# A change to a kernel

A Trainium2 kernel in raw Bass. Each change is traced through the code before it is run; then its result is given, and at the end why.

## The inputs

From the reference program:

~~~python
kernel_name = 'mk_xattn_ffn_d2_seqx_r2_418c9f'
~~~

The reference program's inputs, by name, type and shape:

~~~text
x: float32 [8, 100, 512]
ctx_1024: float32 [8, 722, 512]
L0_xattn_q_w: float32 [512, 512]
L0_xattn_q_b: float32 [512]
L0_xattn_k_w: float32 [512, 512]
L0_xattn_k_b: float32 [512]
L0_xattn_v_w: float32 [512, 512]
L0_xattn_v_b: float32 [512]
L0_xattn_o_w: float32 [512, 512]
L0_xattn_o_b: float32 [512]
L0_ffn_gamma: float32 [512]
L0_ffn_beta: float32 [512]
L0_ffn_Wg: float32 [8, 512]
L0_ffn_bg: float32 [8]
L0_ffn_W1: float32 [8, 2048, 512]
L0_ffn_b1: float32 [8, 2048]
L0_ffn_W2: float32 [8, 512, 2048]
L0_ffn_b2: float32 [8, 512]
L1_xattn_ln_g: float32 [512]
L1_xattn_ln_b: float32 [512]
L1_xattn_Wq: float32 [512, 1024]
L1_xattn_Wkv: float32 [512, 2048]
L1_xattn_Wm: float32 [512, 1024]
L1_xattn_Wo: float32 [1024, 512]
L1_xattn_bo: float32 [512]
L1_ffn_w_router: float32 [8, 512]
L1_ffn_w_gate: float32 [8, 1024, 512]
L1_ffn_w_up: float32 [8, 1024, 512]
L1_ffn_w_down: float32 [8, 512, 1024]
L1_ffn_ln_gamma: float32 [512]
L1_ffn_ln_beta: float32 [512]
~~~

## The kernel

This version passes the check below. Parts that the changes do not touch are left out, as marked.

~~~python
from contextlib import ExitStack
import numpy as np
import concourse.bass as bass
from concourse import mybir
F32 = mybir.dt.float32
F32R = mybir.dt.float32r
I32 = mybir.dt.int32
U32 = mybir.dt.uint32
ALU = mybir.AluOpType
ACT = mybir.ActivationFunctionType
AX = mybir.AxisListType.X
B, T, D, S = 8, 100, 512, 722
DC = D // 128
# ... lines 14 to 18 left out
H1, HD1 = 16, 64
INNER = H1 * HD1
IC = INNER // 128
KEYS = T + S
MB = [(T + 128 * i, min(128, KEYS - T - 128 * i)) for i in range(-(-S // 128))]
KB1 = [(0, T)] + MB
# ... lines 25 to 27 left out
    def __init__(self, eng, sem, first=0):
        self.eng, self.sem, self.first, self.n = eng, sem, first, 0
# ... lines 30 to 37 left out
class Core:
    def __init__(self, nc, ctx, a):
        self.nc, self.ctx, self.a, self.sems = nc, ctx, a, []
        self.ps = ctx.enter_context(nc.psum_tensor("banks", [128, 8, 512], F32))
        self.x = self.sb(ctx, "x_res", [T, B, D])
        self.ident = self.sb(ctx, "ident", [128, 128])
        self.nhalf = self.sb(ctx, "nhalf", [T, B])
        self.st = self.sb(ctx, "stats", [T, B, 6])
# ... lines 46 to 51 left out
    def sb(self, ctx, name, shape, dt=F32):
        return ctx.enter_context(self.nc.sbuf_tensor(name, shape, dt))
    def sem(self, name):
        self.sems.append(self.nc.alloc_semaphore(name=name))
        return self.sems[-1]
# ... lines 57 to 60 left out
def after(eng, sem, n):
    if type(n) is not int or n > 0:
        eng.wait_ge(sem, n)
def bc(ap, n):
    return ap.unsqueeze(len(ap.shape)).broadcast_to(list(ap.shape) + [n])
def aggregate(k, own, st, mv, rs, var_ready, some=range(B)):
# ... lines 67 to 77 left out
def at(tile, b):
    return tile[:, bass.ds(b, 1), :].rearrange("p b d -> p (b d)")
def attention_0(k):
    nc, a, ps = k.nc, k.a, k.ps
    with ExitStack() as c:
# ... lines 83 to 88 left out
        wv, wo = ([k.sb(c, f"a0_{n}_{part}", [128, DC, D], F32R) for part in ("hi", "lo")] for n in ("wv", "wo"))
        ctxT = [k.sb(c, f"a0_ctx{u}", [128, DC, T]) for u in range(2)]
# ... lines 91 to 97 left out
        PT = [k.sb(c, f"a0_PT{u}", [T, H0, T]) for u in range(2)]
        yT = [[k.sb(c, f"a0_y{part}{u}", [128, DC, T], F32R) for part in ("hi", "lo")] for u in range(2)]
        st = k.sb(c, "a0_st", [T, B, 6])
# ... lines 101 to 113 left out
        ctx_in = [k.sem(f"a0_ctx_in{u}") for u in range(2)]
# ... lines 115 to 119 left out
        pt, pts = k.sem("a0_pt_done"), k.sem("a0_pts_done")
        own_v = k.sem("a0_dve_own")
# ... lines 122 to 133 left out
        with nc.Block() as block:
# ... lines 135 to 189 left out
                def turn(b, u, first=False):
                    pe.wait_ge(m["xn"], done(b))
                    if not first:
                        pe.wait_ge(pts, 4 * b - 3)
                    for cc in range(DC):
                        mm = nc.tensor.transpose(ps[:, 6, T * cc:T * cc + T],
                                                 xn[u][:, 128 * cc:128 * cc + 128], k.ident[0:T, 0:T])
                    mm.then_inc(m["t"], 1)
# ... lines 198 to 224 left out
                def scores(b, u, part):
                    if part == 0:
                        pe.wait_ge(m["ks"], done(b))
                        pe.wait_ge(m["nm"], b + AHEAD)
                    for g in (2 * part, 2 * part + 1):
                        mm = nc.tensor.matmul(ps[0:T, g, 0:4 * T], qT[u][:, g, :],
                                              kD[u][:, g, :, :].rearrange("p h t -> p (h t)"),
                                              start=True, stop=True)
                    if part == 1:
                        mm.then_inc(m["s"], 1)
# ... lines 235 to 247 left out
                def attended(b, u, last):
                    pe.wait_ge(m["vs"], done(b))
                    if not last:
                        pe.wait_ge(m["ks"], done(b + 1))
                    for g in range(4):
                        pe.wait_ge(pts, 4 * b + g + 3)
                        for h in range(4 * g, 4 * g + 4):
                            mm = nc.tensor.matmul(ps[HD0 * (h % 4):HD0 * (h % 4) + HD0, 4, T * g:T * g + T],
                                                  v[u][:, HD0 * h:HD0 * h + HD0], PT[u][:, h, :],
                                                  start=True, stop=True)
                    mm.then_inc(m["y"], 1)
                def output(b, u, last):
                    pe.wait_ge(m["ys"], done(b))
                    if not last:
                        pe.wait_ge(m["vs"], done(b + 1))
                    pe.wait_ge(wl_done, 2)
                    split_product(yT[u], wo).then_inc(m["o"], 1)
# ... lines 265 to 270 left out
                def step(n, u, last):
                    projections(n, u)
                    turn_probabilities(n - 1, 1 - u, False)
                    scores(n, u, 0)
                    attended(n - 1, 1 - u, False)
                    scores(n, u, 1)
                    if not last:
                        turn(n + 1, 1 - u)
                    output(n - 1, 1 - u, False)
# ... lines 280 to 285 left out
            def _(dve):
# ... lines 287 to 308 left out
                def keys(b, u):
                    dve.wait_ge(m["kk"], done(b))
                    for r in range(4):
                        q = slice(32 * r, 32 * r + 32)
                        ins = nc.vector.tensor_tensor(kD[u][q, :, r, :],
                                                      ps[q, 4, 0:DC * T].rearrange("p (c t) -> p c t", c=DC),
                                                      bc(kb[q, :], T), ALU.add)
                    ins.then_inc(m["ks"], 1)
                def values(b, u):
                    dve.wait_ge(m["v"], done(b))
                    nc.vector.tensor_tensor(v[u][:], ps[0:T, 5, :], vb[:], ALU.add).then_inc(m["vs"], 1)
# ... lines 320 to 332 left out
                def highest(b, u, own, last=False):
                    dve.wait_ge(m["s"], done(b))
                    sc = ps[0:T, 0:4, 0:4 * T].rearrange("p g (h t) -> p g h t", h=4)
# ... lines 336 to 345 left out
                def normalise(b, u, own):
                    dve.wait_ge(m["e"], done(b))
                    own.link(nc.vector.reciprocal(rinv[:], sums[u][:]))
                    nc.vector.tensor_tensor(P[u][:], P[u][:], bc(rinv[:], T), ALU.mult).then_inc(m["p"], 1)
                def add_output(b, own):
                    dve.wait_ge(m["o"], done(b))
                    xb = at(k.x, b)
                    own.link(nc.vector.tensor_tensor(xb, xb, ps[0:T, 5, :], ALU.add))
                    nc.vector.tensor_tensor(xb, xb, ob[:], ALU.add).then_inc(m["os"], 1)
                    dve.wait_ge(m["os"], done(b))
                    nc.vector.bn_stats(at(k.st, b), xb)
# ... lines 357 to 375 left out
                def step(n, u, last):
                    own = Steps(dve, own_v, HEAD + STEP * (n - 1))
                    queries(n, u)
                    normalise(n - 1, 1 - u, own)
                    keys(n, u)
                    values(n, u)
                    if not last:
                        normalise_rows(n + 1, 1 - u)
                        context_low(n + 1, 1 - u)
                    attended_low(n - 1, 1 - u)
                    highest(n, u, own, last)
                    add_output(n - 1, own)
                    assert own.n == STEP
# ... lines 389 to 395 left out
            def _(act):
                act.sem_inc(m["e"], AHEAD)
                act.sem_inc(m["yh"], AHEAD)
                act.sem_inc(m["ch"], AHEAD)
# ... lines 400 to 427 left out
                def step(n, u, last):
                    if not last:
                        context_high(n + 1, 1 - u)
                    copy_turned(n - 1, 1 - u)
                    exponents(n, u)
                over_batches(act.Fori, head, step, copy_turned)
def route(k, layer, rows):
    nc, a, ps = k.nc, k.a, k.ps
    L = f"r{layer}_"
    with ExitStack() as c:
# ... lines 438 to 453 left out
        before = k.sb(c, L + "before", [T, B + 1, E])
# ... lines 455 to 466 left out
        both = k.sem(L + "both_norms")
        own_v, own_p, started = k.sem(L + "dve_own"), k.sem(L + "pool_own"), k.sem(L + "first_passes")
# ... lines 469 to 631 left out
def experts(k, layer, rows_in, s1=None):
    nc, a, ps = k.nc, k.a, k.ps
    L = f"e{layer}_"
    gated = layer == 1
    FG = 2 if gated else 4
    NB = 4 * FG
    ups = ["wgate", "wup"] if gated else ["w1"]
    CH = len(ups) + 1
    OUT = CH - 1
# ... lines 641 to 644 left out
    with ExitStack() as c:
# ... lines 646 to 662 left out
        c_in, x_in, ahead = k.sem(L + "c_in"), k.sem(L + "x_in"), k.sem(L + "ahead")
# ... lines 664 to 677 left out
        with nc.Block() as block:
            @block.sync
            def _(sp):
# ... lines 681 to 689 left out
                def load(j, e, chunks):
                    for g, i in chunks:
                        q = g * CH + i
                        src = a[ups[i] if i < OUT else f"wout{layer}"][bass.ds(e * FG + g, 1)]
# ... lines 694 to 697 left out
                first = expert(0)
# ... lines 699 to 730 left out
            def _(pe):
# ... lines 732 to 735 left out
                def turn(j):
                    pe.wait_ge(x_in, j * 16 + 16)
                    pe.wait_ge(xf_v, j + 1)
                    pe.wait_ge(xf_a, j + 1)
                    for s in range(2):
                        for cc in range(DC):
                            mm = nc.tensor.transpose(ps[:, 6 + s, 128 * cc:128 * cc + 128],
                                                     xs[:, s, 128 * cc:128 * cc + 128], k.ident[:])
                    mm.then_inc(t_done, 1)
                turn(0)
                with pe.Fori(0, n) as j:
                    for kb in range(NB + LAG):
                        if kb < NB:
# ... lines 749 to 752 left out
                            cut = slice(128 * (kb % 4), 128 * (kb % 4) + 128)
                            for i in range(len(ups)):
                                if kb % 4 == 0:
                                    pe.wait_ge(lo_done, Q * j + Q + g * CH + i + 1)
                                bank = 2 * i + kb % 2 if gated else kb % 4
                                wh, wl = hi[g % 2][i], lo[g % 2][i]
                                terms = [(w, x, cc) for cc in range(DC) for w, x in ((wh, xh), (wh, xl), (wl, xh))]
# ... lines 760 to 765 left out
                        if kb >= LAG:
# ... lines 767 to 774 left out
                            for s in range(2):
                                cut = slice(128 * s, 128 * s + 128)
# ... lines 777 to 895 left out
def combine(k, layer):
    nc, a, ps = k.nc, k.a, k.ps
    L = f"c{layer}_"
    EARLY = B - 2
    with ExitStack() as c:
# ... lines 901 to 911 left out
        wt, wc = k.sem(L + "turned"), k.sem(L + "dT_ready")
        dr, added = k.sem(L + "diagonals"), k.sem(L + "added")
        own_v = k.sem(L + "dve_own")
        fin, stored = k.sem(L + "out_ready"), k.sem(L + "stored")
        va, ri = k.sem(L + "variance"), k.sem(L + "rstd")
        with nc.Block() as block:
# ... lines 918 to 955 left out
            def _(dve):
# ... lines 957 to 978 left out
                else:
# ... lines 980 to 982 left out
                    for part in (slice(0, EARLY), slice(EARLY, B)):
# ... lines 984 to 991 left out
                        nc.vector.tensor_scalar(rs[:, part], mv[:, part, 1], EPS, None, ALU.add).then_inc(va, 1)
                    for b in range(B):
                        dve.wait_ge(ri, 1 if b < EARLY else 2)
                        nc.vector.scalar_tensor_tensor(out=k.x[:, b, :], in0=z[:, b, :], scalar=rs[:, b:b + 1],
                                                       in1=k.x[:, b, :], op0=ALU.mult, op1=ALU.add).then_inc(fin, 1)
class Attention1:
    AHEAD = 2
    def __init__(self, k, ctx):
        nc = k.nc
        self.q = nc.dram_tensor("own_q", (B, 128, IC, T), F32, kind="Internal").ap()
        self.kk = nc.dram_tensor("own_k", (B, 128, IC, T), F32, kind="Internal").ap()
        self.v = nc.dram_tensor("own_v", (B, T, INNER), F32, kind="Internal").ap()
        self.wo = k.sb(ctx, "a1_wo", [128, IC, D])
        self.gam = k.sb(ctx, "a1_gam", [128, DC])
# ... lines 1006 to 1012 stand in the diff
    def chunk(a, n):
        w, first = [(a["Wq"], 0), (a["Wkv"], 0), (a["Wkv"], INNER), (a["Wm"], 0)][n // 2]
        first += 512 * (n % 2)
        return w[:, first:first + 512].rearrange("(c p) n -> p c n", p=128)
def project(k, s1):
    nc, a, ps = k.nc, k.a, k.ps
    N = 4 * T
    with ExitStack() as c:
        CHUNKS = 8
        later = [k.sb(c, f"p_raw{n}", [128, DC, 512]) for n in range(4)]
        raw = [s1.ahead(n) if n < s1.AHEAD else later[n % 4][:] for n in range(CHUNKS)]
# ... lines 1024 to 1034 left out
        va, ri, own_v = k.sem("p_variance"), k.sem("p_rstd"), k.sem("p_dve_own")
        xn_r, t_done = k.sem("p_xn_ready"), k.sem("p_transposed")
        xf_v, ctx_in = k.sem("p_xf_dve"), k.sem("p_ctx_in")
# ... lines 1038 to 1040 left out
        pj, st_a, st_v = k.sem("p_projected"), k.sem("p_staged_act"), k.sem("p_staged_dve")
        st_out, st_free = k.sem("p_stored"), k.sem("p_stage_free")
        v_st, v_out = [k.sem(f"p_v_staged{u}") for u in range(2)], [k.sem(f"p_v_stored{u}") for u in range(2)]
        def row_bank(b, cc):
            return 4 + 2 * (b % 2) + cc // 2
        def out_of(t, i, half):
            return t[4 * half:4 * half + 4, :, 4 * i:4 * i + 4, :].rearrange("b p m t -> p b (m t)")
        with nc.Block() as block:
            @block.sync
            def _(sp):
                sp.sem_inc(st_free, 2)
                for n in range(s1.AHEAD, CHUNKS):
# ... lines 1053 to 1062 stand in the diff
                for t, n in ((s1.q, 0), (s1.kk, 1)):
                    for i in range(2):
                        for half in range(2):
                            g = 4 * n + 2 * i + half
                            pool.wait_ge(st_a, 2 * g + 2 + 2)
                            pool.wait_ge(st_v, 2 * g + 2 + 2)
                            pool.dma_start(out_of(t, i, half), stage[half][:].rearrange("p b m t -> p b (m t)"))\
                                .then_inc(st_out, 16)
                            pool.wait_ge(st_out, 16 * (g + 1))
                            pool.sem_inc(st_free, 1)
                for n in range(2):
                    for b in range(B):
                        u = b % 2
                        pool.wait_ge(v_st[u], 4 * n + b // 2 + 1)
                        pool.dma_start(s1.v[b][:, 512 * n:512 * n + 512], vst[u][:]).then_inc(v_out[u], 16)
# ... lines 1078 to 1080 left out
            def _(pe):
                pe.sem_inc(pj, 8)
                def turn(b):
                    pe.wait_ge(xn_r, b + 1)
                    if b >= 2:
                        pe.wait_ge(xf_r, b - 1)
                        pe.wait_ge(xf_v, b - 1)
                    for cc in range(DC):
                        mm = nc.tensor.transpose(ps[:, row_bank(b, cc), T * cc:T * cc + T],
                                                 xn[b % 2][:, 128 * cc:128 * cc + 128], k.ident[0:T, 0:T])
                    mm.then_inc(t_done, 1)
                for b in range(5):
                    turn(b)
                for t in range(2):
                    for i in range(2):
                        pe.wait_ge(lo_done, 2 * t + i + 1)
                        for half in range(2):
                            if t == 0 and i == 0:
                                pe.wait_ge(xl_r, 4 * half + 4)
                            for m in range(4):
                                job = 8 * i + 4 * half + m
                                pe.wait_ge(st_v if m % 2 else st_a, 8 * t + job // 2 + 1)
                                terms = [(w, x, cc) for cc in range(DC)
# ... lines 1104 to 1108 left out
                                mm.then_inc(pj, 1)
                                if t == 0 and job < 3:
                                    turn(5 + job)
                for n in range(2):
                    pe.wait_ge(lo_done, 4 + n + 1)
                    for b in range(B):
# ... lines 1115 to 1118 left out
                        terms = [(x, w, cc) for cc in range(DC)
# ... lines 1120 to 1123 left out
                        mm.then_inc(pj, 1)
            def staged_v(eng, copy, u):
                def run(n):
                    for b in range(u, B, 2):
                        eng.wait_ge(pj, 8 + 32 + 8 * n + b + 1)
                        if 4 * n + b // 2 >= 1:
                            eng.wait_ge(v_out[u], 16 * (4 * n + b // 2))
# ... lines 1131 to 1133 left out
            def _(dve):
# ... lines 1135 to 1157 left out
                for b in range(B):
                    if b >= 2:
                        dve.wait_ge(t_done, b - 1)
                    nc.vector.tensor_scalar(xn[b % 2][:], k.x[:, b, :], mv[:, b, 0:1], rs[:, b:b + 1],
                                            ALU.subtract, ALU.mult).then_inc(xn_r, 1)
# ... lines 1163 to 1169 left out
                for t in range(2):
                    for i in range(2):
                        for half in range(2):
                            dve.wait_ge(st_free, 4 * t + 2 * i + half + 1)
                            for m in (1, 3):
                                job = 8 * i + 4 * half + m
                                dve.wait_ge(pj, 16 * t + job + 8 + 1)
# ... lines 1177 to 1191 left out
            def _(act):
                act.sem_inc(st_a, 2)
                nc.scalar.copy(hi[0][:], raw[0]).then_inc(hi_done, 1)
                for b in range(B):
# ... lines 1196 to 1202 left out
                    nc.scalar.copy(xh[:, :, T * b:T * b + T], xf[:, :, T * b:T * b + T]).then_inc(xh_r, 1)
                def high(n, dst):
                    if n >= s1.AHEAD:
                        act.wait_ge(w_in[n], 16)
                    nc.scalar.copy(dst, raw[n]).then_inc(hi_done, 1)
                for t in range(2):
                    for i in range(2):
                        for half in range(2):
                            act.wait_ge(st_free, 4 * t + 2 * i + half + 1)
                            for m in (0, 2):
                                job = 8 * i + 4 * half + m
                                act.wait_ge(pj, 16 * t + job + 8 + 1)
                                nc.scalar.activation(stage[half][:, :, m, :], ps[:, m, 0:N].rearrange("p (b t) -> p b t", t=T),
                                                     ACT.Identity, scale=scale[t]).then_inc(st_a, 1)
                            if half == 0:
                                if i == 0:
                                    act.wait_ge(pj, 16 * t + 8)
                                    high(2 * t + 1, hi[1][:])
                                else:
                                    act.wait_ge(pj, 16 * t + 16)
                                    high(2 * t + 2, hi[0][:])
                run = staged_v(act, nc.scalar.copy, 0)
                act.wait_ge(pj, 8 + 32)
                high(5, hi[1][:])
                high(6, s1.wm[0][:, :, 0:512])
                run(0)
                high(7, s1.wm[0][:, :, 512:1024])
# ... lines 1230 to 1367 stand in the diff
                            r = slice(HD1 * two, HD1 * two + HD1)
                            mm = nc.tensor.matmul(ps[0:T, 2 * two + f, 0:wide], q[s][r, :],
# ... lines 1370 to 1479 stand in the diff
                    nc.vector.tensor_reduce(nmax[:, h:h + 1], two_banks(2 * two)[0:T, 0:KEYS], AX, ALU.max, negate=True)\
                        .then_inc(nm, 1)
                def normalise(p, m, two):
                    h = 2 * m + two
                    dve.wait_ge(ex, 2 * p + two + 1)
                    nc.vector.reciprocal(rinv[:, h:h + 1], sums[:, h:h + 1]).then_inc(ri, 1)
# ... lines 1486 to 1579 stand in the diff
        def routed(layer, s1=None):
            with ExitStack() as c:
                rows = k.sb(c, f"rows{layer}", [T, B, D])
                route(k, layer, rows)
                k.end_stage()
                experts(k, layer, rows, s1)
                k.end_stage()
        attention_0(k)
        k.end_stage()
        with ExitStack() as shared:
            s1 = Attention1(k, shared)
            routed(0, s1)
            combine(k, 0)
            k.end_stage()
            s1.context_weights(k, shared)
# ... lines 1595 to 1632 left out
~~~

## The check

Each version is built for the chip and then run in the instruction-level simulator with its race detector on. The run must end, and the outputs must be finite and agree with the reference within bounds. A version can fail by a data race, a semaphore race, a deadlock, NaN or inf, wrong values, a read of memory that it has not written, or a refusal by the build. The simulator fills memory that was never written with NaN and refuses most reads of bytes that still belong to an earlier tile.

## Change 1, to the kernel above

~~~diff
--- before.py
+++ after.py
@@ -1006,7 +1006,7 @@
         self.bet = k.sb(ctx, "a1_bet", [128, DC])
     def context_weights(self, k, ctx):
         self.wm = [k.sb(ctx, f"a1_wm{n}", [128, DC, INNER], F32R) for n in range(2)]
-        self.craw = [k.sb(ctx, f"a1_craw{u}", [128, DC, 128]) for u in range(3)]
+        self.craw = [k.sb(ctx, f"a1_craw{u}", [128, S]) for u in range(2)]
     def ahead(self, n):
         return self.wo[:, 4 * n:4 * n + 4, :]
     @staticmethod
@@ -1053,10 +1053,9 @@
                     if n >= s1.AHEAD + 4:
                         sp.wait_ge(lo_done, n - 3)
                     sp.dma_start(raw[n], s1.chunk(a, n)).then_inc(w_in[n], 16)
-                for nb in range(3):
-                    sp.dma_start(s1.craw[nb][:], a["ctxT"][0].rearrange("(c p) s -> p c s", p=128)
-                                 [:, :, 128 * nb:128 * nb + 128]).then_inc(ctx_in, 16)
-                sp.wait_ge(ctx_in, 48)
+                for cc in range(2):
+                    sp.dma_start(s1.craw[cc][:], a["ctxT"][0, 128 * cc:128 * cc + 128, :]).then_inc(ctx_in, 16)
+                sp.wait_ge(ctx_in, 32)
             @block.gpsimd
             def _(pool):
                 root(k, pool, rs[:], va, ri, 1)
@@ -1230,138 +1229,121 @@
                 run(1)
 def attend(k, s1):
     nc, a, ps = k.nc, k.a, k.ps
-    NB = len(MB)
-    NV = 2 * NB
-    ORDER = [(0, 0), (1, 0), (0, 1), (1, 1)] + [(nb, g) for nb in range(2, NB) for g in range(2)]
-    FINAL = [max(n for n in range(NV) if ORDER[n][0] == nb) for nb in range(NB)]
-    MIDDLE = {0: 0, 1: 2, 2: 3, 3: 5, 4: 7, 5: 9, 6: 10, 7: 11}
-    END = {0: 1, 2: 4, 3: 6, 4: 8}
-    def between(m, left):
-        return "output" if m == 1 else "values" if left >= 1 and m in END else "attended"
-    SPLIT = {0: (1, 2), 1: (1, 3), 2: (1, 4), 3: (1, 5), 6: (2, 0), 7: (2, 1)}
+    HALF = [(0, 362), (362, S - 362)]
     WIDE = [(0, 512), (512, KEYS - 512)]
     SLOTS = 4
-    assert KEYS - 512 >= 256 and len(MIDDLE) + len(END) == NV
+    PAIRS = B * IC
+    OUTPUT_AT = 1
+    SPLIT_AT = {1 + cc: cc for cc in range(DC)}
     with ExitStack() as c:
-        craw = s1.craw
-        ch = [k.sb(c, f"a1_ch{u}", [128, DC, 128], F32R) for u in range(3)]
-        cl = [k.sb(c, f"a1_cl{u}", [128, DC, 128], F32R) for u in range(3)]
+        craw = s1.craw + [k.sb(c, f"a1_craw{u}", [128, S]) for u in range(2, DC)]
+        ch = [k.sb(c, f"a1_ch{u}", [128, DC, S], F32R) for u in range(2)]
+        cl = [k.sb(c, f"a1_cl{u}", [128, DC, S], F32R) for u in range(2)]
         q = [k.sb(c, f"a1_q{u}", [128, T]) for u in range(SLOTS)]
         kT = [k.sb(c, f"a1_kT{u}", [128, KEYS]) for u in range(SLOTS)]
-        v = [k.sb(c, f"a1_v{u}", [128, len(KB1), INNER]) for u in range(2)]
+        v = [k.sb(c, f"a1_v{u}", [128, len(KB1), 128]) for u in range(SLOTS)]
         P = [k.sb(c, f"a1_P{u}", [T, KEYS]) for u in range(4)]
         PT = [k.sb(c, f"a1_PT{u}", [128, len(KB1), T]) for u in range(4)]
-        yT = k.sb(c, "a1_yT", [128, IC, T])
+        yT = [k.sb(c, f"a1_yT{u}", [128, IC, T]) for u in range(2)]
         bo = k.sb(c, "a1_bo", [T, D])
         nmax = k.sb(c, "a1_nmax", [T, H1])
         sums = k.sb(c, "a1_sums", [T, H1])
         rinv = k.sb(c, "a1_rinv", [T, H1])
-        craw_in = [k.sem(f"a1_craw_in{u}") for u in range(3)]
+        craw_in = [k.sem(f"a1_craw_in{cc}") for cc in range(DC)]
         ch_done, cl_done = k.sem("a1_ch_done"), k.sem("a1_cl_done")
-        qk_in = [k.sem(f"a1_qk_in{u}") for u in range(SLOTS)]
-        v_in = [k.sem(f"a1_v_in{u}") for u in range(2)]
-        val, val_v, val_a = k.sem("a1_values"), k.sem("a1_values_dve"), k.sem("a1_values_act")
-        tk, k_a, k_v = k.sem("a1_keys_turned"), k.sem("a1_keys_act"), k.sem("a1_keys_dve")
+        qk_in = [k.sem(f"a1_qk_in{s}") for s in range(SLOTS)]
+        v_in = [k.sem(f"a1_v_in{s}") for s in range(SLOTS)]
+        pj, k_a, k_v = k.sem("a1_projected"), k.sem("a1_keys_act"), k.sem("a1_keys_dve")
+        vt, v_done = k.sem("a1_values_turned"), k.sem("a1_values_copied")
         sc, nm, ex = k.sem("a1_scores"), k.sem("a1_max"), k.sem("a1_exp")
         ri, pn, pt = k.sem("a1_rinv"), k.sem("a1_prob"), k.sem("a1_prob_turned")
-        pt_v, pt_a = k.sem("a1_probT_dve"), k.sem("a1_probT_act")
+        pt_a, pt_v = k.sem("a1_probT0_act"), k.sem("a1_probT1_dve")
         yd, ys = k.sem("a1_y"), k.sem("a1_yT_ready")
         o_in = k.sem("a1_o_in")
         od, os_, own_v = k.sem("a1_o"), k.sem("a1_added"), k.sem("a1_dve_own")
         def two_banks(n):
             return ps[:, n:n + 2, :].rearrange("p a n -> p (a n)")
         def over_steps(eng, step):
-            def body(b, u, left):
-                for m in range(2, IC):
-                    step(b, u, m, left)
-                for m in range(2):
-                    step(b + 1, 1 - u, m, left - 1 if left < 2 else 2 if type(b) is not int else B - 2 - b)
-            for m in range(2):
-                step(0, 0, m, 2)
+            def batch(b, u):
+                for m in range(IC):
+                    step(b, u, m)
+            batch(0, 0)
             with eng.Fori(0, (B - 2) // 2) as i:
-                body(2 * i, 0, 2)
-                body(2 * i + 1, 1, 2)
-            body(B - 2, 0, 1)
-            body(B - 1, 1, 0)
+                batch(2 * i + 1, 1)
+                batch(2 * i + 2, 0)
+            batch(B - 1, 1)
         def exists(p):
-            return type(p) is not int or 0 <= p < B * IC
+            return type(p) is not int or 0 <= p < PAIRS
+        def later(b):
+            return type(b) is not int or b < B - 1
         with nc.Block() as block:
             @block.sync
             def _(sp):
-                def context(b, nb):
-                    b, nb = b + nb // NB, nb % NB
-                    if type(b) is int and b >= B:
-                        return
-                    first, size = MB[nb][0] - T, MB[nb][1]
-                    after(sp, cl_done, NB * b + nb - 2)
-                    src = a["ctxT"][bass.ds(b, 1)].rearrange("b (c p) s -> p (b c) s", p=128)
-                    sp.dma_start(craw[nb % 3][:, :, 0:size], src[:, :, first:first + size])\
-                        .then_inc(craw_in[nb % 3], 16)
+                def context(b, cc):
+                    after(sp, cl_done, DC * (b - 1) + cc + 1)
+                    sp.dma_start(craw[cc][:], a["ctxT"][bass.ds(b, 1), 128 * cc:128 * cc + 128, :]
+                                 .rearrange("b p s -> p (b s)")).then_inc(craw_in[cc], 16)
                 def own(b, m):
                     b, m = b + m // IC, m % IC
-                    if not exists(IC * b + m):
+                    p, s = IC * b + m, m % SLOTS
+                    if not exists(p):
                         return
-                    s = m % SLOTS
-                    after(sp, sc, IC * b + m - SLOTS + 1)
+                    after(sp, sc, p - SLOTS + 1)
                     sp.dma_start(q[s][:], s1.q[bass.ds(b, 1), :, m, :].rearrange("b p t -> p (b t)"))\
                         .then_inc(qk_in[s], 16)
                     sp.dma_start(kT[s][:, 0:T], s1.kk[bass.ds(b, 1), :, m, :].rearrange("b p t -> p (b t)"))\
                         .then_inc(qk_in[s], 16)
-                def own_values(b, u):
-                    after(sp, yd, IC * (b - 1))
-                    sp.dma_start(v[u][0:T, 0, :], s1.v[bass.ds(b, 1)].rearrange("b t n -> t (b n)"))\
-                        .then_inc(v_in[u], 16)
-                for u in range(3):
-                    sp.sem_inc(craw_in[u], 16)
+                    after(sp, yd, p - SLOTS + 1)
+                    sp.dma_start(v[s][0:T, 0, :], s1.v[bass.ds(b, 1), :, 128 * m:128 * m + 128]
+                                 .rearrange("b t n -> t (b n)")).then_inc(v_in[s], 16)
+                for cc in range(2):
+                    sp.sem_inc(craw_in[cc], 16)
+                for cc in range(2, DC):
+                    context(0, cc)
                 for m in range(SLOTS - 1):
                     own(0, m)
-                own_values(0, 0)
-                own_values(1, 1)
                 sp.dma_start(s1.wo[:], a["Wo"].rearrange("(c p) n -> p c n", p=128)).then_inc(o_in, 16)
                 sp.dma_start(bo[:], a["bo"].partition_broadcast(T)).then_inc(o_in, 16)
-                for nb in range(3, NB + 4):
-                    context(0, nb)
-                def step(b, u, m, left):
-                    if left >= 0:
-                        own(b, m + SLOTS - 1)
-                    if m in SPLIT and left >= SPLIT[m][0]:
-                        context(b + SPLIT[m][0], SPLIT[m][1] + 2)
-                    if m == 1 and left >= 1 and not (type(b) is int and b == 0):
-                        own_values(b + 1, 1 - u)
+                def step(b, u, m):
+                    own(b, m + SLOTS - 1)
+                    if m in SPLIT_AT and later(b):
+                        context(b + 1, SPLIT_AT[m])
                 over_steps(sp, step)
             @block.tensor
             def _(pe):
-                def values(b, n, bank):
-                    nb, g = ORDER[n]
-                    size = MB[nb][1]
-                    pe.wait_ge(cl_done, NB * b + nb + 1)
-                    terms = [(x, w, cc) for cc in range(DC) for x, w in
-                             ((ch[nb % 3], s1.wm[0]), (ch[nb % 3], s1.wm[1]), (cl[nb % 3], s1.wm[0]))]
-                    for t, (x, w, cc) in enumerate(terms):
-                        mm = nc.tensor.matmul(ps[0:size, bank, :], x[:, cc, 0:size],
-                                              w[:, cc, 512 * g:512 * g + 512],
-                                              start=t == 0, stop=t == len(terms) - 1)
-                    mm.then_inc(val, 1)
-                def values_copied(b, n):
-                    pe.wait_ge(val_v if n % 2 else val_a, NB * b + n // 2 + 1)
-                def values_ahead(b, n):
-                    if n == 0:
-                        values_copied(b, NV - 1)
+                def memory(p, b, u, m, half, first=False):
+                    if half == 0:
+                        after(pe, k_a, p)
                     else:
-                        values_copied(b + 1, n - 1)
-                    if n == FINAL[0] + 1:
-                        pe.wait_ge(os_, b + 1)
-                    values(b + 1, n, 6)
-                def keys(p, m, u):
-                    after(pe, pt_v, 2 * p - 4)
-                    after(pe, pt_a, 2 * p - 4)
+                        after(pe, k_v, p)
+                    start, wide = HALF[half]
+                    for cc in range(DC):
+                        if m == 0 and half == 0:
+                            pe.wait_ge(cl_done, DC * b + cc + 1)
+                        cut = slice(128 * m, 128 * m + 128)
+                        for t, (w, x) in enumerate(((s1.wm[0], ch[u]), (s1.wm[0], cl[u]), (s1.wm[1], ch[u]))):
+                            mm = nc.tensor.matmul(ps[:, 6 + half, 0:wide], w[:, cc, cut], x[:, cc, start:start + wide],
+                                                  start=cc == 0 and t == 0, stop=cc == DC - 1 and t == 2)
+                    mm.then_inc(pj, 1)
+                def memory_ahead(b, u, m, half):
+                    if exists(IC * b + m + 2):
+                        if m + 2 < IC:
+                            memory(IC * b + m + 2, b, u, m + 2, half)
+                        else:
+                            memory(IC * b + m + 2, b + 1, 1 - u, m + 2 - IC, half)
+                def turn_values(p, m):
+                    pe.wait_ge(k_a, p + 1)
+                    pe.wait_ge(k_v, p + 1)
+                    after(pe, pt_v, p - 1)
                     for nb, (first, size) in enumerate(MB):
-                        o = 128 * nb
-                        mm = nc.tensor.transpose(ps[:, 4 + o // 512, o % 512:o % 512 + size],
-                                                 v[u][0:size, 1 + nb, 128 * m:128 * m + 128], k.ident[0:size, 0:size])
-                    mm.then_inc(tk, 1)
-                def scores(p, m):
+                        mm = nc.tensor.transpose(ps[0:size, 4 + nb // 4, 128 * (nb % 4):128 * (nb % 4) + 128],
+                                                 kT[m % SLOTS][:, first:first + size], k.ident[:])
+                    mm.then_inc(vt, 1)
+                def scores(p, b, m):
                     s = m % SLOTS
+                    pe.wait_ge(qk_in[s], 32 * (2 * b + m // SLOTS + 1))
+                    pe.wait_ge(k_a, p + 1)
+                    pe.wait_ge(k_v, p + 1)
                     after(pe, ex, 2 * p)
                     for f, (first, wide) in enumerate(WIDE):
                         for two in range(2):
@@ -1370,110 +1352,80 @@
                                                   kT[s][r, first:first + wide], start=True, stop=True)
                     mm.then_inc(sc, 1)
                 def turn(p, m, two):
-                    h = 2 * p + two
-                    pe.wait_ge(pn, h + 1)
-                    after(pe, pt_v, h)
-                    after(pe, pt_a, h)
+                    pe.wait_ge(pn, 2 * p + two + 1)
+                    if two == 0:
+                        after(pe, v_done, p + 2 if exists(p + 1) else p + 1)
+                    else:
+                        pe.wait_ge(pt_a, p + 1)
                     for n, (first, size) in enumerate(KB1):
                         mm = nc.tensor.transpose(ps[0:size, 4 + n // 5, T * (n % 5):T * (n % 5) + T],
                                                  P[(2 * m + two) % 4][:, first:first + size], k.ident[0:T, 0:T])
                     mm.then_inc(pt, 1)
-                def attended(p, m, u):
-                    pe.wait_ge(pt_v, 2 * p + 2)
-                    pe.wait_ge(pt_a, 2 * p + 2)
-                    pe.wait_ge(ys, p - 1 + 2)
+                def attended(p, b, m):
+                    s = m % SLOTS
+                    pe.wait_ge(pt_a, p + 1)
+                    pe.wait_ge(pt_v, p + 1)
+                    pe.wait_ge(v_done, p + 1)
+                    pe.wait_ge(v_in[s], 16 * (2 * b + m // SLOTS + 1))
+                    after(pe, ys, p - 1)
                     for n, (first, size) in enumerate(KB1):
                         for two in range(2):
-                            h = 2 * m + two
-                            mm = nc.tensor.matmul(ps[64 * two:64 * two + 64, 7, 128 * (m % 2):128 * (m % 2) + T],
-                                                  v[u][0:size, n, HD1 * h:HD1 * h + HD1], PT[h % 4][0:size, n, :],
+                            y = slice(256 + 128 * (m % 2), 256 + 128 * (m % 2) + T)
+                            mm = nc.tensor.matmul(ps[HD1 * two:HD1 * two + HD1, 5, y],
+                                                  v[s][0:size, n, HD1 * two:HD1 * two + HD1],
+                                                  PT[(2 * m + two) % 4][0:size, n, :],
                                                   start=n == 0, stop=n == len(KB1) - 1)
                     mm.then_inc(yd, 1)
-                def step(b, u, m, left):
-                    p = IC * b + m
-                    if left >= 0:
-                        pe.wait_ge(qk_in[m % SLOTS], 32 * (2 * b + m // SLOTS + 1))
-                        pe.wait_ge(k_a, p + 1)
-                        pe.wait_ge(k_v, p + 1)
-                        scores(p, m)
-                    ahead = left >= (1 if m == IC - 1 else 0)
-                    if ahead:
-                        if m == IC - 1:
-                            values_copied(b + 1, NV - 2)
-                            keys(p + 1, 0, 1 - u)
-                        else:
-                            if m + 1 == IC // 2:
-                                values_copied(b, NV - 1)
-                            keys(p + 1, m + 1, u)
-                    what = between(m, left)
-                    def heads():
-                        if exists(p - 2):
-                            if m == 2:
-                                pe.wait_ge(v_in[u], 8 * (b - u) + 16)
-                            attended(p - 2, (m - 2) % IC, u if m >= 2 else 1 - u)
-                    if what != "attended":
-                        heads()
-                    if left >= 1 and m in MIDDLE:
-                        values_ahead(b, MIDDLE[m])
-                    if exists(p - 1):
-                        if ahead:
-                            pe.wait_ge(k_a, p + 2)
-                            pe.wait_ge(k_v, p + 2)
-                        turn(p - 1, (m - 1) % IC, 0)
-                    if what == "attended":
-                        heads()
-                    elif what == "values":
-                        values_ahead(b, END[m])
-                    elif exists(p - 2):
-                        output(b, left)
-                    if exists(p - 1):
-                        turn(p - 1, (m - 1) % IC, 1)
-                def output(b, left):
-                    pe.wait_ge(ys, IC * b + 2)
-                    if left >= 1:
-                        values_copied(b + 1, MIDDLE[1])
-                    elif type(b) is int:
-                        pe.wait_ge(os_, b)
+                def output(b, u):
+                    pe.wait_ge(ys, IC * (b + 1))
+                    if later(b):
+                        pe.wait_ge(k_a, IC * (b + 1) + OUTPUT_AT + 3)
                     for j in range(IC):
-                        mm = nc.tensor.matmul(ps[0:T, 6, :], yT[:, j, :], s1.wo[:, j, :],
+                        mm = nc.tensor.matmul(ps[0:T, 6, :], yT[u][:, j, :], s1.wo[:, j, :],
                                               start=j == 0, stop=j == IC - 1)
                     mm.then_inc(od, 1)
-                for n in range(NV):
-                    if n >= 4:
-                        values_copied(0, n - 4)
-                    values(0, n, n % 4)
-                values_copied(0, NV - 2)
-                values_copied(0, NV - 1)
-                keys(0, 0, 0)
+                def back(b, m):
+                    return (b, m - 1) if m >= 1 else (b - 1, IC - 1)
+                def step(b, u, m):
+                    p = IC * b + m
+                    scores(p, b, m)
+                    prev = exists(p - 1)
+                    if prev:
+                        turn(p - 1, back(b, m)[1], 0)
+                    if m == OUTPUT_AT + 1:
+                        after(pe, os_, b)
+                    memory_ahead(b, u, m, 0)
+                    if prev:
+                        turn(p - 1, back(b, m)[1], 1)
+                    memory_ahead(b, u, m, 1)
+                    if exists(p + 1):
+                        turn_values(p + 1, (m + 1) % IC)
+                    if prev:
+                        attended(p - 1, *back(b, m))
+                    if m == OUTPUT_AT and exists(p - IC):
+                        output(b - 1, 1 - u)
+                for half in range(2):
+                    memory(0, 0, 0, 0, half)
+                for half in range(2):
+                    memory(1, 0, 0, 1, half)
+                turn_values(0, 0)
                 pe.wait_ge(o_in, 32)
                 over_steps(pe, step)
-            def copy_values(eng, copy, done, b, u, n, bank):
-                nb, g = ORDER[n]
-                size = MB[nb][1]
-                eng.wait_ge(val, NV * b + n + 1)
-                copy(v[u][0:size, 1 + nb, 512 * g:512 * g + 512], ps[0:size, bank, :]).then_inc(done, 1)
-            def begin(split, evacuate):
-                for nb in range(3):
-                    split(0, nb)
-                for n in range(NV):
-                    evacuate(0, 0, n, n % 4)
-                    if n in FINAL and FINAL.index(n) + 3 < NB + 2:
-                        split(0, FINAL.index(n) + 3)
+                for two in range(2):
+                    turn(PAIRS - 1, IC - 1, two)
+                attended(PAIRS - 1, B - 1, IC - 1)
+                output(B - 1, 1)
             @block.vector
             def _(dve):
-                dve.sem_inc(os_, 1)
-                def split(b, nb):
-                    b, nb = b + nb // NB, nb % NB
-                    size = MB[nb][1]
-                    dve.wait_ge(ch_done, NB * b + nb + 1)
-                    nc.vector.tensor_tensor(cl[nb % 3][:, :, 0:size], craw[nb % 3][:, :, 0:size],
-                                            ch[nb % 3][:, :, 0:size].bitcast(F32), ALU.subtract).then_inc(cl_done, 1)
-                def evacuate(b, u, n, bank):
-                    if n % 2 == 1:
-                        copy_values(dve, nc.vector.tensor_copy, val_v, b, u, n, bank)
+                def split(b, u, cc):
+                    dve.wait_ge(ch_done, DC * b + cc + 1)
+                    nc.vector.tensor_tensor(cl[u][:, cc, :], craw[cc][:], ch[u][:, cc, :].bitcast(F32), ALU.subtract)\
+                        .then_inc(cl_done, 1)
                 def keys(p, m):
-                    dve.wait_ge(tk, p + 1)
-                    nc.vector.tensor_copy(kT[m % SLOTS][:, T + 512:KEYS], ps[:, 5, 0:S - 512]).then_inc(k_v, 1)
+                    dve.wait_ge(pj, 2 * p + 2)
+                    start, wide = HALF[1]
+                    nc.vector.tensor_copy(kT[m % SLOTS][:, T + start:T + start + wide], ps[:, 7, 0:wide])\
+                        .then_inc(k_v, 1)
                 def highest(p, m, two):
                     h = 2 * m + two
                     dve.wait_ge(sc, p + 1)
@@ -1486,94 +1438,91 @@
                     dve.wait_ge(ri, 2 * p + two + 1)
                     nc.vector.tensor_scalar(P[h % 4][:], P[h % 4][:], rinv[:, h:h + 1], None, ALU.mult)\
                         .then_inc(pn, 1)
-                def turned(p, m, two):
-                    dve.wait_ge(pt, 2 * p + two + 1)
-                    nc.vector.tensor_copy(PT[(2 * m + two) % 4][:, 5:7, :].rearrange("p n t -> p (n t)"),
-                                          ps[:, 5, 0:2 * T]).then_inc(pt_v, 1)
-                def step(b, u, m, left):
+                def turned(p, m):
+                    dve.wait_ge(pt, 2 * p + 2)
+                    to = PT[(2 * m + 1) % 4]
+                    nc.vector.tensor_copy(to[:, 0:5, :].rearrange("p n t -> p (n t)"), ps[:, 4, 0:5 * T])
+                    nc.vector.tensor_copy(to[:, 5:7, :].rearrange("p n t -> p (n t)"), ps[:, 5, 0:2 * T])\
+                        .then_inc(pt_v, 1)
+                def add_output(b):
+                    xb = at(k.x, b)
+                    dve.wait_ge(od, b + 1)
+                    nc.vector.tensor_tensor(xb, xb, ps[0:T, 6, :], ALU.add).then_inc(os_, 1)
+                    dve.wait_ge(os_, b + 1)
+                    nc.vector.tensor_tensor(xb, xb, bo[:], ALU.add).then_inc(own_v, 1)
+                    dve.wait_ge(own_v, b + 1)
+                    nc.vector.bn_stats(at(k.st, b), xb)
+                def step(b, u, m):
                     p = IC * b + m
-                    if left >= 0:
-                        highest(p, m, 0)
-                        highest(p, m, 1)
-                    if left >= (1 if m == IC - 1 else 0):
-                        keys(p + 1, (m + 1) % IC)
-                    if left >= 0:
-                        normalise(p, m, 0)
-                        normalise(p, m, 1)
-                    if left >= 1 and m in MIDDLE:
-                        evacuate(b + 1, 1 - u, MIDDLE[m], 6)
+                    highest(p, m, 0)
+                    highest(p, m, 1)
+                    normalise(p, m, 0)
                     if exists(p - 1):
-                        turned(p - 1, (m - 1) % IC, 0)
-                    if left >= 1 and m in END:
-                        evacuate(b + 1, 1 - u, END[m], 6)
-                    if exists(p - 1):
-                        turned(p - 1, (m - 1) % IC, 1)
-                    if m in SPLIT and left >= SPLIT[m][0]:
-                        split(b + SPLIT[m][0], SPLIT[m][1])
-                    if m == 1 and exists(p - 2):
-                        xb = at(k.x, b - 1)
-                        dve.wait_ge(od, b)
-                        nc.vector.tensor_tensor(xb, xb, ps[0:T, 6, :], ALU.add).then_inc(own_v, 1)
-                        dve.wait_ge(own_v, b)
-                        nc.vector.tensor_tensor(xb, xb, bo[:], ALU.add).then_inc(os_, 1)
-                        dve.wait_ge(os_, b + 1)
-                        nc.vector.bn_stats(at(k.st, b - 1), xb)
-                begin(split, evacuate)
-                keys(0, 0)
+                        turned(p - 1, (m - 1) % IC)
+                    normalise(p, m, 1)
+                    if exists(p + 2):
+                        keys(p + 2, (m + 2) % IC)
+                    if m in SPLIT_AT and later(b):
+                        split(b + 1, 1 - u, SPLIT_AT[m])
+                    if m == OUTPUT_AT and exists(p - IC):
+                        add_output(b - 1)
+                for cc in range(DC):
+                    split(0, 0, cc)
+                for m in range(2):
+                    keys(m, m)
                 over_steps(dve, step)
+                turned(PAIRS - 1, IC - 1)
+                add_output(B - 1)
             @block.scalar
             def _(act):
-                act.sem_inc(ys, 2)
-                def split(b, nb):
-                    b, nb = b + nb // NB, nb % NB
-                    size = MB[nb][1]
-                    act.wait_ge(craw_in[nb % 3], 32 * b + 16 * (nb // 3) + 16)
-                    pb, pn_ = (b, nb - 3) if nb >= 3 else (b - 1, nb + 3)
-                    after(act, val, NV * pb + FINAL[pn_] + 1)
-                    nc.scalar.copy(ch[nb % 3][:, :, 0:size], craw[nb % 3][:, :, 0:size]).then_inc(ch_done, 1)
-                def evacuate(b, u, n, bank):
-                    if n % 2 == 0:
-                        copy_values(act, nc.scalar.copy, val_a, b, u, n, bank)
+                def split(b, u, cc):
+                    act.wait_ge(craw_in[cc], 16 * b + 16)
+                    nc.scalar.copy(ch[u][:, cc, :], craw[cc][:]).then_inc(ch_done, 1)
                 def keys(p, m):
-                    act.wait_ge(tk, p + 1)
-                    nc.scalar.copy(kT[m % SLOTS][:, T:T + 512], ps[:, 4, :]).then_inc(k_a, 1)
+                    act.wait_ge(pj, 2 * p + 1)
+                    start, wide = HALF[0]
+                    nc.scalar.copy(kT[m % SLOTS][:, T + start:T + start + wide], ps[:, 6, 0:wide]).then_inc(k_a, 1)
                 def exponent(p, m, two):
                     h = 2 * m + two
                     act.wait_ge(nm, 2 * p + two + 1)
                     nc.scalar.activation(P[h % 4][:], two_banks(2 * two)[0:T, 0:KEYS], ACT.Exp, bias=nmax[:, h:h + 1],
                                          accum_out=sums[:, h:h + 1]).then_inc(ex, 1)
-                def turned(p, m, two):
-                    act.wait_ge(pt, 2 * p + two + 1)
-                    nc.scalar.copy(PT[(2 * m + two) % 4][:, 0:5, :].rearrange("p n t -> p (n t)"), ps[:, 4, 0:5 * T])\
-                        .then_inc(pt_a, 1)
-                def attended(p, m):
+                def turned(p, m):
+                    act.wait_ge(pt, 2 * p + 1)
+                    to = PT[2 * m % 4]
+                    nc.scalar.copy(to[:, 0:5, :].rearrange("p n t -> p (n t)"), ps[:, 4, 0:5 * T])
+                    nc.scalar.copy(to[:, 5:7, :].rearrange("p n t -> p (n t)"), ps[:, 5, 0:2 * T]).then_inc(pt_a, 1)
+                def values(p, m):
+                    act.wait_ge(vt, p + 1)
+                    to = v[m % SLOTS]
+                    nc.scalar.copy(to[:, 1:5, :].rearrange("p n d -> p (n d)"), ps[:, 4, :])
+                    nc.scalar.copy(to[:, 5:7, :].rearrange("p n d -> p (n d)"), ps[:, 5, 0:256]).then_inc(v_done, 1)
+                def attended(p, u, m):
                     act.wait_ge(yd, p + 1)
-                    nc.scalar.copy(yT[:, m, :], ps[:, 7, 128 * (m % 2):128 * (m % 2) + T]).then_inc(ys, 1)
-                def step(b, u, m, left):
+                    y = slice(256 + 128 * (m % 2), 256 + 128 * (m % 2) + T)
+                    nc.scalar.copy(yT[u][:, m, :], ps[:, 5, y]).then_inc(ys, 1)
+                def step(b, u, m):
                     p = IC * b + m
-                    if left >= (1 if m == IC - 1 else 0):
-                        keys(p + 1, (m + 1) % IC)
-                    if left >= 0:
-                        exponent(p, m, 0)
-                        exponent(p, m, 1)
-                    what = between(m, left)
-                    if exists(p - 2) and what != "attended":
-                        attended(p - 2, (m - 2) % IC)
-                    if left >= 1 and m in MIDDLE:
-                        evacuate(b + 1, 1 - u, MIDDLE[m], 6)
                     if exists(p - 1):
-                        turned(p - 1, (m - 1) % IC, 0)
-                    if exists(p - 2) and what == "attended":
-                        attended(p - 2, (m - 2) % IC)
-                    if what == "values":
-                        evacuate(b + 1, 1 - u, END[m], 6)
+                        turned(p - 1, (m - 1) % IC)
+                    exponent(p, m, 0)
+                    exponent(p, m, 1)
+                    if exists(p + 2):
+                        keys(p + 2, (m + 2) % IC)
+                    if exists(p + 1):
+                        values(p + 1, (m + 1) % IC)
                     if exists(p - 1):
-                        turned(p - 1, (m - 1) % IC, 1)
-                    if m in SPLIT and left >= SPLIT[m][0]:
-                        split(b + SPLIT[m][0], SPLIT[m][1])
-                begin(split, evacuate)
-                keys(0, 0)
+                        attended(p - 1, u if m >= 1 else 1 - u, (m - 1) % IC)
+                    if m in SPLIT_AT and later(b):
+                        split(b + 1, 1 - u, SPLIT_AT[m])
+                for cc in range(DC):
+                    split(0, 0, cc)
+                for m in range(2):
+                    keys(m, m)
+                values(0, 0)
                 over_steps(act, step)
+                turned(PAIRS - 1, IC - 1)
+                attended(PAIRS - 1, 1, IC - 1)
 def build(nc, a):
     with ExitStack() as ctx:
         k = Core(nc, ctx, a)
~~~

### Trace

1. The diff, hunk by hunk.
   - `context_weights`: `craw` goes from three `[128, DC, 128]` tiles to two `[128, S]`.
   - `project`, sync: two row-block loads, `ctx_in` to 32.
   - `attend` set-up: keys are now projected from the memory (`ch`, `cl`, `wm`), and values are transposes of `kT`. `v` has four slots, `yT` two, and there are new semaphores `pj`, `vt`, `v_done`.
   - sync: `context`, `own` with `v_in`, initial increments on `craw_in`.
   - tensor: `memory` (banks 6, 7), `turn_values` and `turn` (banks 4, 5), `scores` (banks 0-3), `attended` (bank 5, columns 256 up), `output` (bank 6).
   - vector: `split`, `keys` (bank 7), `normalise`, `turned` for odd heads, `add_output`.
   - scalar: `split`, `keys` (bank 6), `exponent`, `turned` for even heads, `values`, `attended`.

2. Shapes. S=722, T=100, KEYS=822, IC=8, PAIRS=64. `HALF` is (0,362),(362,360), each within one bank of 512. `MB` has six blocks, the last of 82 rows. `turn_values` puts blocks 0-3 in bank 4 (512 columns) and blocks 4, 5 in bank 5 columns 0-255. `turn` puts five blocks of 100 in bank 4 and two in bank 5 columns 0-199. `attended` writes bank 5 columns 256-355 or 384-483. The column ranges are disjoint, but the bank is shared across engines.

3. Space. Per partition in bytes: removed `v` 2×7×1024×4=57344, `ch`+`cl` 12288, `craw` 6144, `yT` 3200. Added `v` 4×7×128×4=14336, `ch`+`cl` 4×4×722×4=46208, `craw` 4×2888=11552, `yT` 6400. Old 78976, new 78496. Growth is negative; in the shared scope `craw` falls from 6144 to 5776.

4. Reads of unwritten PSUM. In block 5 of `turn_values` only 82 rows of bank 5 columns 128-255 are written, yet `values` copies `ps[:, 5, 0:256]` on all 128 partitions. Rows 82-127 there hold older data: bank 5 was used in `project` by `row_bank` over all 128 partitions, for `b` odd: 4+2+cc//2=6,7; for `b` even: 4 and 5, columns 0-199 with T·cc for cc = 2, 3. So is bank 5 column 200-255, rows 82-127, ever written? `attention_0` writes `split_product` to bank 5 on T rows. Data copied to `v` rows 82-127 would not be consumed, since `attended` slices `v[s][0:size]` with size 82. Likewise `PT` is read `[0:size]`, and `turned` copies all 128 partitions of bank 4 and 5, as the removed code did with `ps[:, 5, 0:2 * T]`. For `turn`, block 0 has 100 rows, so rows 100-127 of bank 4 columns 0-99 come from the earlier `turn_values`, written. Whether bank 5's rows count as written depends on expert lines left out; `experts` transposes use banks 6 and 7, and `two_banks`-like use is hidden. The old code wrote bank 5 by `keys` transposes on 128 partitions, columns 0-209, so its copy of 0-199 was covered on all rows. Here rows 100-127 of block 0 columns are the same kind. Uncovered is rows 82-127, columns 200-255. In `experts`, CH=2 for layer 0: `bank = kb % 4` for the ungated branch, so output banks lie beyond 3: two fp32 output accumulators at [128, 512] need two banks for s=0, 1, and banks 4 and 5 are the remaining ones beside 6 + s. Two token halves of 128 rows each over D=512 fill whole banks 4 and 5. That fits the printed allocation, though the writing line is left out.

5. Bank 6 and 7 traffic. `memory(p, half 0)` waits `k_a >= p`: for p=2 that is keys(0), keys(1) copied, so bank 6 is free. `output(b-1)` at m=1 comes after memory p+2 for m=3 was issued; it waits `k_a >= 8(b+1)+4`, where its argument is b-1, so 8b+4: keys of pairs up to 8b+3 copied. Next `memory` into bank 6 at m=2 waits `os_ >= b`, and add_output(b-1) gives os_=b. Bank 7 uses `k_v`. The last output(7) has no wait on k_a, but `scores(63)` waited `k_a >= 64`. Closed.

6. Banks 4 and 5, in order on PE: `turn(p-1,0)`, `turn(p-1,1)`, `turn_values(p+1)`, `attended(p-1)`. At p=1: turn(0,0) waits `v_done >= 2`, since p+2 with its argument 0 gives 2. v_done=2 comes from values(1), whose turn_values(1) was issued in step 0. turn(0,1) waits pt_a>=1. turn_values(2) waits pt_v >= 1. Then attended(0) writes bank 5 and waits `v_done >= 1` only, plus pt_a, pt_v >= 1. ACT's values(2) may read bank 5 after `vt >= 3`, concurrent with attended(0) writing bank 5.

7. Is that closed by anything? `turn_values(2)` increments `vt` on its last transpose; ACT then copies bank 4 and then `ps[:, 5, 0:256]`. Meanwhile PE starts `attended(p-1)`, whose waits at p=1 are pt_a≥1, pt_v≥1, v_done≥1 (already 2), v_in, and ys≥0 skipped. None needs v_done=3. So TensorE writes bank 5 columns 256-355 while ScalarE reads bank 5 columns 0-255, all quadrants. The Trainium skill's PSUM page states that any two engines touching the same bank and 32-partition quadrant at once collide, at disjoint columns too. Does ACT's order delay it? ACT's step: turned(p-1), exponent ×2, keys(p+2), values(p+1), then attended(p-1). values(p+1) precedes attended's copy, so it falls exactly in the window of the 14 matmuls.

8. Other side: is the next turn(p) safe against ACT's `attended(p-1)` read of bank 5? turn(p,0) at step p+1 waits `pn` and v_done ≥ p+2, both before ACT's attended(p-1) copy (after values(p+1) gives v_done=p+2). It does not wait `ys`. turn(p,0) writes bank 5 columns 0-199 while ACT may read columns 256 up: a second opening of the same kind, softened by the fact that scores(p+1) stands between.

9. Deadlock check for the loop at p=1. PE scores(1) needs ex≥2: ACT exponent(0). ACT then keys(2) needs pj≥5: memory(2,half 0), issued in PE step 0 after k_a≥2. values(1) needs vt≥2, whose turn_values(1) needs k_a, k_v≥2 from preludes. DVE turned(0) in step 1 follows normalise(1,0), which needs ex≥3, from ACT after turned(0), which needs pt≥1. PE turn(0,1) needs pt_a≥1, fine. No cycle appears. In the last step, p=63 at m=7, turn(63,0) waits v_done ≥64. Fine.

10. Semaphores. `craw_in` cc 0, 1 start at 16 by `sem_inc`, and the next load adds 16 after `cl_done` reaches the block's count; wait `16*b+16` is per slot. `qk_in` takes two DMAs of 16 per slot per use, guarded by `sc`, and the exact total 32 is waited. `ch[1-u]` rewritten by split(b+1) at step m=1..4: its last reader, memory for batch b-1, ended at pair 8b-1; ACT at step m=1 has passed keys(8b+3), whose pj follows it. DVE's cl is gated by ch_done. `v` slot reuse by ACT: values(p+1) writes slot (p+1)%4, last read by attended(p-3), and ACT waited yd for it. Closed.

11. Weighing: steps 5, 9 and 10 hold together, and the values arithmetic is sound. The finding of step 7 stands: after turn_values(p+1), nothing orders ACT's read of bank 5 against PE's attended(p-1) writes to bank 5, repeated for nearly every pair. The forecast is a data race, a PSUM bank conflict in bank 5. The doubt is whether the detector counts same-bank disjoint columns; the printed check speaks of a race detector, and the skill says the hardware raises an error.

Verdict before the run: it fails with a data race (chance of passing: 22 in 100).

### Result

The version failed with a data race.

~~~text
PsumBankConflict: PSUM bank conflict (core 0): PE WRITE(banks) and the earlier Activation READ(banks) both use PSUM bank 4, partitions 0-31, and nothing orders them: the earlier instruction is Activation instruction #506 and engine PE is only synchronized with Activation instructions through #505.
Prior Instruction I-8115 : ACT TensorCopy wait:S[a1_values_turned]>=1 out=[dt.float32@a1_v0_set+128:[[896, 128], [1, 512]]] in=[dt.float32@banks_set+2048:[[4096, 128], [1, 512]]] 
Current Instruction I-4544 :  PE Matmult wait:S[a1_keys_dve]>=2 out=[dt.float32@banks_set+2048:[[4096, 128], [1, 128]]] in=[dt.float32@ident_set:[[128, 128], [1, 128]], dt.float32@a1_kT1_set+100:[[822, 128], [1, 128]]] start_tensor_calc=True stop_tensor_calc=True is_transpose=True tile_size=(128, 128) tile_position=(0, 0) 
~~~

## Trying a fix

PE's transpose reads `a1_kT1` and waits `a1_keys_dve` >= 2, so it is block 0 of `turn_values(1, 1)`, writing bank 4. Activation #506 is `values(0, 0)` copying bank 4 to `a1_v0`; PE is ordered only through #505. The added `turn_values` waits `k_a`, `k_v` and, above zero, `pt_v`, never `v_done`. Later calls follow `turn(p - 1, ..., 0)`, which waits for it, but step 0 has no previous pair. Waiting `v_done` for the argument's count supplies the order where bank 4 is reused. The same slip in bank 5: `attended(p - 1)` does not wait for `values(p + 1)` (step 7 of the trace), and `turn(p, ..., 0)` does not wait for ACT's copy of pair p - 1 (step 8). These need `v_done` and `ys`.

~~~diff
--- before.py
+++ after.py
@@ -1336,4 +1336,5 @@
                     pe.wait_ge(k_v, p + 1)
                     after(pe, pt_v, p - 1)
+                    after(pe, v_done, p)
                     for nb, (first, size) in enumerate(MB):
                         mm = nc.tensor.transpose(ps[0:size, 4 + nb // 4, 128 * (nb % 4):128 * (nb % 4) + 128],
@@ -1356,4 +1357,5 @@
                     if two == 0:
                         after(pe, v_done, p + 2 if exists(p + 1) else p + 1)
+                        after(pe, ys, p)
                     else:
                         pe.wait_ge(pt_a, p + 1)
@@ -1366,5 +1368,5 @@
                     pe.wait_ge(pt_a, p + 1)
                     pe.wait_ge(pt_v, p + 1)
-                    pe.wait_ge(v_done, p + 1)
+                    pe.wait_ge(v_done, p + 3 if exists(p + 2) else p + 1)
                     pe.wait_ge(v_in[s], 16 * (2 * b + m // SLOTS + 1))
                     after(pe, ys, p - 1)
~~~

Every TensorE write to banks 4 and 5 now follows ACT's earlier reads. The counts can be reached: in step p, `values(p + 1)` needs only `turn_values(p + 1)`, issued before `attended(p - 1)`, and the copy counted by `ys` needs only the previous step's `attended`. The tail asks for `v_done` 64 and `ys` 63. Space does not change. The main remaining risk is ACT's copy of bank 5 rows 82 to 127, whose earlier writers are partly left out, or another hidden conflict. Chance of passing: 83 in 100.

The patched version passed the check.

The run confirms that the three waits together clear the check; it tested no hunk alone, and the version was not run on a chip. The patch cures the fault, at the price that `attended(p - 1)` can no longer overlap `values(p + 1)`. The forecast's "needs only `turn_values(p + 1)`" is false: ACT's queue also puts `exponent` and `keys` ahead, though both can finish. Its "needs only the previous step's `attended`" is false in the same way: in ACT's queue that copy stands behind `values(p + 1)`, which can finish too. `after(pe, ys, p - 1)` in `attended` is redundant.

## Why change 1 failed

The rule comes from the message and agrees with the Trainium skill's PSUM page: two engines on one bank and quadrant must be ordered.

Before the change, `step` waited `k_a` and `k_v` >= p + 1 ahead of `keys(p + 1, ...)`, so the copies of the previous keys had left banks 4 and 5 before the next transposes, in step 0 too.

A chip could go wrong if the two met in time: the page records errors and wrong reads, and the transposes would also overwrite the values being copied. Not run on a chip.

The trace in hindsight. The outcome was reached by another pair: step 7 blamed bank 5, `attended(0)` against `values(2)`; the message has bank 4, one trip earlier. Step 6 gave its waits from "At p=1" on, so those of step 0 were not traced there. Step 9 listed `turn_values(1)` as needing "k_a, k_v≥2" without asking for `v_done`.

Step 7's "ys≥0 skipped" is false: the argument is -1 (skipped all the same). Step 9 puts `turn(63, 0)` in the last step; it is issued in the tail, after `over_steps`, and in the last step it is `turn(62, 0)` that waits for `v_done` 64.

By the printed waits, the pairs of steps 7 and 8 are also unordered; no run reported them, and the patched version orders both. Step 4 misplaced a printed write: in `project`, `T * cc` for cc = 2, 3 gives columns 200-399 of bank 5, not 0-199, on all 128 partitions, so its "Uncovered is rows 82-127, columns 200-255" is false. Step 4 guessed at left-out writes; the runs do not settle which lines made them, nor whether the check counts disjoint columns in one bank, since the reported pair overlaps in columns 0-127.

To carry over. When two producers take turns on a PSUM bank, trace the first trips, where a guard such as `after(eng, sem, n)` emits no wait for n = 0 and a guarding call is skipped, and check that each write to the bank, at whatever columns, is still ordered after the previous reader's copy.
